# A change to a kernel

A Trainium2 kernel in raw Bass. Each change is traced through the code before it is run; then its result is given, and at the end why.

## The inputs

The reference program's inputs, by name, type and shape:

~~~text
x: float32 [128, 64, 384]
adj: int32 [128, 64, 64]
L0_gnn_W1: float32 [384, 384]
L0_gnn_b1: float32 [384]
L0_gnn_W2: float32 [384, 384]
L0_gnn_b2: float32 [384]
L0_gnn_W3: float32 [384, 384]
L0_gnn_b3: float32 [384]
L0_gnn_W4: float32 [384, 384]
L0_gnn_b4: float32 [384]
L1_gnn_E: float32 [80, 128]
L1_gnn_Wadj: float32 [384, 384]
L1_gnn_badj: float32 [384]
L1_gnn_Wrev: float32 [384, 384]
L1_gnn_brev: float32 [384]
L1_gnn_Wself: float32 [384, 384]
L1_gnn_bself: float32 [384]
L1_gnn_Wr: float32 [384, 128]
L1_gnn_br: float32 [384]
L1_gnn_Wrr: float32 [384, 128]
L1_gnn_brr: float32 [384]
~~~

## The kernel

This version passes the check below. Parts that the changes do not touch are left out, as marked.

~~~python
from contextlib import ExitStack
import concourse.bass as bass
from concourse import mybir
F32 = mybir.dt.float32
F32R = mybir.dt.float32r
F16 = mybir.dt.float16
I32 = mybir.dt.int32
ALU = mybir.AluOpType
ACT = mybir.ActivationFunctionType
AX = mybir.AxisListType
P = 128
GRAPHS, N, D = 128, 64, 384
TILES = 4
W = TILES * P
ST = GRAPHS * N // W
C = D // P
R = 128
REL, REL_REV = 1, 41
EPS = 1e-5
H_SCALE = 64.0
F_SCALE = 1024.0
ATT_SCALE = 1.0 / (28.0 * H_SCALE * H_SCALE)
BIG = 1e9 / ATT_SCALE
LO = 32
J_YZ = 0
J_T = (6, 7, 13)
J_X1 = (8, 9, 11, 12)
J_ADJT = 10
J_ATT = 13
J_AGG = (14, 15, 16, 20, 21, 22)
J_H2T = 17
J_SELF, J_ADJ, J_REV = (25, 26, 29, 34), (23, 27, 30, 35), (24, 28, 31, 39)
J_FT, J_AT = 32, 33
J_HT = 36
N_SELF, N_ADJ, N_REV = (3, 4, 7, 10), (1, 5, 8, 11), (2, 6, 9, 12)
class Turn:
    def __init__(self, it, u):
        self.it, self.u = it, u
    def plus(self, n):
        return Turn(self.it, self.u + n)
    @property
    def par(self):
        return self.u % 2
    @property
    def index(self):
        return self.it * 2 + self.u
    def count(self, per, k):
        return self.it * (2 * per) + (self.u * per + k)
    def dma(self, per, k):
        return (self.it + self.u // 2) * (16 * per) + 16 * k
def wait(eng, sem, value):
    if isinstance(value, int) and value <= 0:
        return
    eng.wait_ge(sem, value)
def build(nc, x, adj, w0, b0, E, w1, b1, Wr, br, Wrr, brr, out):
# ... lines 56 to 60 left out
    with ExitStack() as ctx:
        def sb(name, shape, dt=F32):
            return ctx.enter_context(nc.sbuf_tensor(name, shape, dt))
        def sem(name):
            return ctx.enter_context(nc.semaphore(name))
        bank = [ctx.enter_context(nc.psum_tensor(f"bank{i}", [P, 512], F32)) for i in range(8)]
        def ps(job, n=512):
            return bank[job % 8][:, 0:n]
        names = ("G", "W34T", "W3T", "WadjT", "WrevT", "WselfT")
# ... lines 70 to 81 left out
        rows_b = sb("rows_b", [64, D])
        rows_r = sb("rows_r", [64, D], F32R)
        rank = sb("rank", [64, D], F32R)
        id32 = sb("id32", [P, P])
        id16 = sb("id16", [P, P], F16)
        minus_half = sb("minus_half", [P, TILES])
        xin = sb("xin", [P, 2, TILES, D])
        x1 = sb("x1", [P, 2, TILES, D])
        h = sb("h", [P, TILES, D])
        h_hi = sb("h_hi", [P, 2, TILES, D], F16)
        h_lo = sb("h_lo", [P, 2, TILES, D], F16)
        h2_hi = sb("h2_hi", [P, TILES, D], F16)
        h2_lo = sb("h2_lo", [P, TILES, D], F16)
        hT = sb("hT", [P, C, W])
        hT_hi = sb("hT_hi", [P, C, W], F32R)
        hT_lo = sb("hT_lo", [P, C, W], F32R)
        tT = sb("tT", [P, C, W])
        yz_hi = sb("yz_hi", [P, C, TILES, 2 * P], F32R)
        yz_lo = sb("yz_lo", [P, C, TILES, 2 * P], F32R)
        st6 = sb("st6", [P, 2, TILES, 6])
# ... lines 102 to 109 left out
        edges = sb("edges", [P, TILES, N])
        adj_b = sb("adj_b", [P, 2, TILES, 2 * P], F16)
        deg = sb("deg", [P, 2, TILES])
        ind = sb("ind", [P, 2, TILES])
# ... lines 114 to 128 left out
        zm = sb("zm", [P, TILES, N])
        fsum = sb("fsum", [P, TILES])
        frec = sb("frec", [P, TILES])
        Fn = sb("Fn", [P, TILES, P])
        An = sb("An", [P, TILES, P])
        AT = sb("AT", [P, TILES, P])
        fa_hi = sb("fa_hi", [P, TILES, 2 * P], F16)
        fa_lo = sb("fa_lo", [P, TILES, 2 * P], F16)
        def staged(flat, k):
            return flat[:, k * C * D:(k + 1) * C * D].rearrange("p (c d) -> p c d", c=C)
# ... lines 139 to 150 left out
        ident_ready, consts_ready, zeros_ready = sem("ident_ready"), sem("consts_ready"), sem("zeros_ready")
        prep_dve, prep_full, prep_hi, prep_lo = sem("prep_dve"), sem("prep_full"), sem("prep_hi"), sem("prep_lo")
        yz_full = sem("yz_full")
        hT_full = sem("hT_full")
# ... lines 155 to 170 left out
        s_adjT = sem("s_adjT")
        s_drow = sem("s_drow")
        s_h2T_hi = sem("s_h2T_hi")
        s_agg_hi = sem("s_agg_hi")
        s_sc = sem("s_sc")
        s_exp = sem("s_exp")
        s_zexp = sem("s_zexp")
        s_h = sem("s_h")
        s_h_hi = sem("s_h_hi")
        s_fT_hi = sem("s_fT_hi")
        s_AT = sem("s_AT")
        s_af_hi = sem("s_af_hi")
        v_yz_lo = sem("v_yz_lo")
        v_hT_lo = sem("v_hT_lo")
        v_x1 = sem("v_x1")
        v_st = sem("v_st")
        v_mv = sem("v_mv")
        v_ve = sem("v_ve")
        v_nmr = sem("v_nmr")
# ... lines 190 to 208 left out
        g_rstd0 = sem("g_rstd0")
        g_h_lo = sem("g_h_lo")
        g_hT = sem("g_hT")
        FULL = {"G": 1, "W4T": 4, "b1W2": 7, "bias": 8, "W34T": 9, "W3T": 12, "WrT": 15, "WrrT": 16,
                "WadjT": 17, "WrevT": 20, "rows": 23, "WselfT": 24}
        PREP_BANK = {"G": (0, 1, 2), "W4T": (3, 6, 7), "b1W2": (4,), "bias": (4,), "W34T": (0, 1, 3),
                     "W3T": (2, 5, 6), "WrT": (7,), "WrrT": (4,), "WadjT": (0, 1, 3), "rows": (5,),
                     "WrevT": (2, 6, 7), "WselfT": (3, 4, 5)}
        def prep_bank(name, c=0, n=D):
            return bank[PREP_BANK[name][c]][:, 0:n]
        block = ctx.enter_context(nc.Block())
        def turns(eng, body, last):
            body(Turn(0, 0))
            body(Turn(0, 1))
            with eng.Fori(1, ST // 2 - 1) as it:
                body(Turn(it, 0))
                body(Turn(it, 1))
            body(Turn(ST // 2 - 1, 0))
            last(Turn(ST // 2 - 1, 1))
        def is_last(t, ahead):
            return isinstance(t.it, int) and t.index + ahead >= ST
        @block.sync
        def _(sp):
            def load(t):
                sp.dma_start(xin[:, t.par], x_v[t.index]).then_inc(x_in[t.par], 16)
            def load_adj(t):
                sp.dma_start(adj_i[:, t.par], adj_v[t.index]).then_inc(adj_in[t.par], 16)
            def row(v):
                return v.rearrange("(a d) -> a d", a=1)
            def natural(w):
                return w.rearrange("(c p) d -> p c d", p=P)
            for c in range(C):
                for to, w in ((W1n, W1), (W2n, W2)):
                    sp.dma_start(to[:, c], w[c * P:(c + 1) * P]).then_inc(w12_in[c], 16)
            load(Turn(0, 0))
            sp.dma_start(W4n, natural(W4)).then_inc(w_in["W4"], 16)
            for k in range(2):
                sp.dma_start(relE[:, k:k + 1], E[(REL, REL_REV)[k]].rearrange("(r a) -> r a", a=1),
                             allow_slow_non_contiguous=True).then_inc(c_in, 16)
            for to, v in ((b1c, b0[0]), (b3c, b0[2])):
                sp.dma_start(to[:], v.rearrange("(c p) -> p c", p=P), allow_slow_non_contiguous=True).then_inc(c_in, 16)
            for to, v in ((bias0, b0[2]), (b4bc, b0[3])):
                sp.dma_start(to[:], row(v).broadcast_to([P, D])).then_inc(c_in, 16)
            sp.dma_start(W3n[:], natural(W3)).then_inc(w_in["W3"], 16)
            load_adj(Turn(0, 0))
            load_adj(Turn(0, 1))
            for k, w in enumerate((Wr, Wrr)):
                sp.dma_start(WrN[:, k], w.rearrange("(c p) r -> p c r", p=P)).then_inc(r_in, 16)
            sp.wait_ge(consts_ready, 3)
            for part in (0, LO):
                for k, v in enumerate((br, brr, b1[0], b1[1], b1[2])):
# ... lines 260 to 268 left out
            def turn(t):
                if not is_last(t, 2):
                    sp.wait_ge(g_xb, t.count(4, 4))
                    load(t.plus(2))
                    sp.wait_ge(v_adj, t.count(7, 7))
                    load_adj(t.plus(2))
                for i in range(TILES):
                    wait(sp, v_out, t.count(4, i + 1))
                    sp.dma_start(out_v[t.index][:, i], x1[:, t.par, i]).then_inc(out_sent[t.par], 16)
            turns(sp, turn, turn)
            for par in range(2):
                sp.wait_ge(out_sent[par], 16 * TILES * ST // 2)
        @block.gpsimd
        def _(pool):
            nc.gpsimd.memset(id32[:], 0.0).then_inc(zeros_ready, 1)
            nc.gpsimd.memset(id16[:], 0.0).then_inc(zeros_ready, 1)
            pool.wait_ge(zeros_ready, 2)
            for m in (id32, id16):
                nc.gpsimd.affine_select(out=m[:], in_=m[:], compare_op=ALU.not_equal, fill=1.0, base=0,
                                        pattern=[[-1, P]], channel_multiplier=1).then_inc(ident_ready, 1)
            nc.gpsimd.memset(minus_half[:], -0.5).then_inc(consts_ready, 1)
            nc.gpsimd.memset(relL[:], 0.0).then_inc(consts_ready, 1)
            nc.gpsimd.memset(rows_b[:], 0.0).then_inc(consts_ready, 1)
            for m in (adj_b, Fn, An):
                nc.gpsimd.memset(m[:], 0.0).then_inc(consts_ready, 1)
            nc.gpsimd.memset(dcol[:], 0.0).then_inc(consts_ready, 1)
            pool.wait_ge(consts_ready, 7)
            nc.gpsimd.memset(dcol[:, :, 0:2, 4], 1.0).then_inc(consts_ready, 1)
            def rstd_of(t, ready, signal, ln, part):
                pool.wait_ge(*ready)
                nc.gpsimd.tensor_tensor(rstd[:, ln, part], ve[:, ln, part], minus_half[:, part],
                                        ALU.pow).then_inc(signal, 1)
            def norm0(t):
                wait(pool, s_h_hi, t.count(4, 0))
                rstd_of(t, (v_ve0, t.count(1, 1)), g_rstd0, 0, slice(0, TILES))
                wait(pool, yz_full, t.count(6, -6))
                for i in range(TILES):
                    pool.wait_ge(s_h_hi, t.count(4, i + 1))
                    nc.gpsimd.tensor_tensor(h_lo[:, t.par, i], h[:, i], h_hi[:, t.par, i],
                                            ALU.subtract).then_inc(g_h_lo, 1)
            def add_bias(t):
                wait(pool, out_sent[t.par], t.dma(4, 0))
                pool.wait_ge(x_in[t.par], t.dma(1, 1))
                for i in range(TILES):
                    nc.gpsimd.tensor_tensor(x1[:, t.par, i], xin[:, t.par, i], bias0[:], ALU.add).then_inc(g_xb, 1)
            def join_hT(t):
                for c in range(C):
                    pool.wait_ge(v_hT_lo, t.count(3, c + 1))
                    wait(pool, att_full, t.count(1, 0))
                    nc.gpsimd.tensor_tensor(hT[:, c], hT_hi[:, c].bitcast(F32), hT_lo[:, c].bitcast(F32),
                                            ALU.add).then_inc(g_hT, 1)
            def turn(t):
                if not is_last(t, 1):
                    join_hT(t.plus(1))
                    add_bias(t.plus(1))
                for i in range(TILES):
                    rstd_of(t, (v_ve, t.count(4, i + 1)), g_rstd, 1, slice(i, i + 1))
                if not is_last(t, 2):
                    norm0(t.plus(2))
            pool.wait_ge(consts_ready, 1)
            norm0(Turn(0, 0))
            join_hT(Turn(0, 0))
            norm0(Turn(0, 1))
            pool.wait_ge(prep_full, FULL["rows"])
            pool.wait_ge(prep_dve, 9)
            add_bias(Turn(0, 0))
            turns(pool, turn, turn)
        @block.scalar
        def _(act):
            def norm0(t):
                act.wait_ge(x_in[t.par], t.dma(1, 1))
                act.wait_ge(v_nmr0, t.count(1, 1))
                wait(act, v_h2_lo, t.count(4, -4))
                wait(act, g_h_lo, t.count(4, 0))
                for i in range(TILES):
                    nc.scalar.activation(h[:, i], xin[:, t.par, i], ACT.Relu, bias=nmr[:, 0, i:i + 1],
                                         scale=rstd[:, 0, i:i + 1]).then_inc(s_h, 1)
                for i in range(TILES):
                    act.wait_ge(s_h, t.count(4, i + 1))
                    nc.scalar.activation(h_hi[:, t.par, i], h[:, i], ACT.Copy).then_inc(s_h_hi, 1)
            def copy_hT(t):
                for c in range(C):
                    act.wait_ge(hT_full, t.count(3, c + 1))
                    nc.scalar.activation(hT_hi[:, c], ps(J_HT + c), ACT.Copy).then_inc(s_hT_hi, 1)
            def copy_tT(t, c):
                act.wait_ge(t_full, t.count(3, c + 1))
                nc.scalar.activation(tT[:, c], ps(J_T[c]), ACT.Identity,
                                     bias=tb[:, c:c + 1]).then_inc(s_tT, 1)
            def copy_adjT(t):
                act.wait_ge(v_dcol, t.count(11, 1))
                nc.scalar.activation(adj_b[:, t.par, :, 0:P],
                                     bank[J_ADJT % 8][:].bitcast(F16)[:, 0:W].rearrange("p (t i) -> p t i", t=TILES),
                                     ACT.Copy).then_inc(s_adjT, 1)
            def copy_drow(t):
                act.wait_ge(drow_full, t.count(1, 1))
                nc.scalar.activation(drow[:, t.par], bank[J_ADJT % 8][0:64].bitcast(F16)[:, W:2 * W],
                                     ACT.Copy).then_inc(s_drow, 1)
            def norm1(t, i):
                act.wait_ge(v_nmr, t.count(4, i + 1))
                if i == 0 and not is_last(t, 1):
                    wait(act, g_h_lo, t.plus(1).count(4, 4))
                nc.scalar.activation(h[:, i], x1[:, t.par, i], ACT.Relu, bias=nmr[:, 1, i:i + 1],
                                     scale=rstd[:, 1, i:i + 1]).then_inc(s_h2, 1)
                act.wait_ge(s_h2, t.count(4, i + 1))
                nc.scalar.activation(h2_hi[:, i], h[:, i], ACT.Copy).then_inc(s_h2_hi, 1)
            def copy_scores(t):
                act.wait_ge(att_full, t.count(1, 1))
                for g in range(2):
                    r = slice(g * N, (g + 1) * N)
                    last = nc.scalar.activation(sc[r], bank[J_ATT % 8][r].rearrange("p (t j) -> p t j", t=TILES)[:, :, r],
                                                ACT.Copy)
                last.then_inc(s_sc, 1)
            def exp_scores(t):
                act.wait_ge(v_a, t.count(3, 3))
                nc.scalar.activation(e[:], a[:], ACT.Exp, scale=ATT_SCALE).then_inc(s_exp, 1)
            def exp_fusion(t):
                act.wait_ge(v_f, t.count(8, 5))
                nc.scalar.activation(zx[:], z[:], ACT.Exp).then_inc(s_zexp, 1)
            def copy_fT(t):
                act.wait_ge(fT_full, t.count(1, 1))
                nc.scalar.activation(fa_hi[:, :, 0:P], ps(J_FT).rearrange("p (t i) -> p t i", t=TILES),
                                     ACT.Copy, scale=F_SCALE).then_inc(s_fT_hi, 1)
                act.wait_ge(aT_full, t.count(1, 1))
                nc.scalar.activation(AT[:], ps(J_AT).rearrange("p (t i) -> p t i", t=TILES),
                                     ACT.Copy).then_inc(s_AT, 1)
            def copy_af(t):
                act.wait_ge(af_full, t.count(1, 1))
                nc.scalar.activation(fa_hi[:, :, P:2 * P], ps(J_AT).rearrange("p (t i) -> p t i", t=TILES),
                                     ACT.Copy, scale=F_SCALE).then_inc(s_af_hi, 1)
            def pair(job):
                return bank[job % 8][:].rearrange("p (t i) -> p t i", t=2)
            def turn(t):
                n = t.plus(1)
                more = not is_last(t, 1)
                for k in range(2 * C):
                    act.wait_ge(yz_full, t.count(6, k + 1))
                    nc.scalar.activation(yz_hi[:, k // 2, 2 * (k % 2):2 * (k % 2) + 2], pair(J_YZ + k), ACT.Copy,
                                         scale=1.0 / (H_SCALE * F_SCALE)).then_inc(s_yz_hi, 1)
                if more:
                    copy_tT(n, 0)
                    copy_tT(n, 1)
                norm1(t, 0)
                norm1(t, 1)
                if more:
                    copy_adjT(n)
                norm1(t, 2)
                if more:
                    copy_drow(n)
                    copy_tT(n, 2)
                norm1(t, 3)
                def copy_agg(k):
                    act.wait_ge(agg_full, t.count(6, k + 1))
                    nc.scalar.activation(yz_hi[:, k % C, 2 * (k // C):2 * (k // C) + 2], pair(J_AGG[k]),
                                         ACT.Copy).then_inc(s_agg_hi, 1)
                for k in range(C):
                    copy_agg(k)
                if more:
                    copy_scores(n)
                for c in range(C):
                    act.wait_ge(h2T_full, t.count(3, c + 1))
                    nc.scalar.activation(hT_hi[:, c], ps(J_H2T + c), ACT.Copy).then_inc(s_h2T_hi, 1)
                for k in range(C, 2 * C):
                    copy_agg(k)
                if more:
                    exp_scores(n)
                    exp_fusion(n)
                if not is_last(t, 2):
                    norm0(t.plus(2))
                if more:
                    copy_fT(n)
                    copy_af(n)
                if not is_last(t, 2):
                    copy_hT(t.plus(2))
            def copy_weight(name, chunks=range(C)):
                for c in chunks:
                    act.wait_ge(prep_full, FULL[name] + c)
                    nc.scalar.activation(w_hi[name][:, c], prep_bank(name, c), ACT.Copy).then_inc(prep_hi, 1)
            first = Turn(0, 0)
            copy_weight("G")
            norm0(first)
            copy_hT(first)
            act.wait_ge(prep_dve, 4)
            for c in range(C):
                copy_tT(first, c)
            norm0(Turn(0, 1))
            copy_adjT(first)
            copy_scores(first)
            copy_drow(first)
            copy_weight("W34T", (0,))
            exp_scores(first)
            copy_weight("W34T", (1,))
            exp_fusion(first)
            copy_weight("W34T", (2,))
            copy_weight("W3T")
            copy_weight("WadjT")
            copy_weight("WrevT")
            copy_fT(first)
            copy_weight("WselfT")
            copy_af(first)
            copy_hT(Turn(0, 1))
            turns(act, turn, turn)
        @block.vector
        def _(dve):
            def norm0_stats(t):
                dve.wait_ge(x_in[t.par], t.dma(1, 1))
                for i in range(TILES):
                    nc.vector.bn_stats(st6[:, 0, i], xin[:, t.par, i]).then_inc(v_st0, 1)
                dve.wait_ge(v_st0, t.count(4, 4))
                nc.vector.memset(spacer[:], 0.0)
                for i in range(TILES):
                    nc.vector.bn_aggr(mv[:, 0, i], st6[:, 0, i]).then_inc(v_mv0, 1)
                dve.wait_ge(v_mv0, t.count(4, 4))
                wait(dve, g_rstd0, t.count(1, 0))
                nc.vector.tensor_scalar(ve[:, 0], mv[:, 0, :, 1], EPS, H_SCALE ** -2, ALU.add,
                                        ALU.mult).then_inc(v_ve0, 1)
            def norm0_shift(t):
                dve.wait_ge(g_rstd0, t.count(1, 1))
                wait(dve, s_h, t.count(4, 0))
                nc.vector.scalar_tensor_tensor(out=nmr[:, 0], in0=mv[:, 0, :, 0], scalar=-1.0, in1=rstd[:, 0],
                                               op0=ALU.mult, op1=ALU.mult).then_inc(v_nmr0, 1)
            def split_hT(t, c):
                dve.wait_ge(s_hT_hi, t.count(3, c + 1))
                nc.vector.tensor_tensor(hT_lo[:, c], ps(J_HT + c), hT_hi[:, c].bitcast(F32),
                                        ALU.subtract).then_inc(v_hT_lo, 1)
            def masks(t):
                adj_f = mask[:, 0:TILES]
                dve.wait_ge(adj_in[t.par], t.dma(1, 1))
                nc.vector.tensor_copy(adj_f, adj_i[:, t.par]).then_inc(v_adj, 1)
                dve.wait_ge(v_adj, t.count(7, 1))
                nc.vector.tensor_scalar(mask[:, TILES:], adj_f, -1.0, 1.0, ALU.mult, ALU.add).then_inc(v_adj, 1)
                nc.vector.tensor_scalar(neg[:, 0:TILES], adj_f, -1.0, BIG, ALU.add, ALU.mult).then_inc(v_adj, 1)
                nc.vector.tensor_scalar(neg[:, TILES:], adj_f, -BIG, None, ALU.mult).then_inc(v_adj, 1)
                nc.vector.tensor_reduce(deg[:, 0], adj_f, AX.X, ALU.add).then_inc(v_adj, 1)
                if isinstance(t.it, int) and t.index == 0:
                    dve.wait_ge(consts_ready, 8)
                for g in range(2):
                    r = slice(g * N, (g + 1) * N)
                    nc.vector.tensor_copy(adj_b[r, t.par, :, P + g * N:P + (g + 1) * N],
                                          mask[r, 0:TILES]).then_inc(v_adj, 1)
            def degrees(t):
                def done(k):
                    dve.wait_ge(v_dcol, t.count(11, k))
                adjT = bank[J_ADJT % 8][:].bitcast(F16)[:, 0:W].rearrange("p (t i) -> p t i", t=TILES)
                dve.wait_ge(adjT_full, t.count(1, 1))
                dve.wait_ge(v_adj, t.count(7, 7))
# ... lines 514 to 517 left out
                done(3)
                nc.vector.tensor_scalar(noedge[:], ind[:, 0], -1.0, 1.0, ALU.mult, ALU.add).then_inc(v_dcol, 1)
                nc.vector.reciprocal(rdeg[:], degc[:]).then_inc(v_dcol, 1)
                for half in range(2):
                    nc.vector.tensor_copy(dcol[:, :, half, 0:2],
                                          deg[:].rearrange("p k t -> p t k")).then_inc(v_dcol, 1)
                    nc.vector.tensor_copy(dcol[:, :, half, 2:4],
                                          ind[:].rearrange("p k t -> p t k")).then_inc(v_dcol, 1)
                done(5)
                nc.vector.tensor_scalar(rdeg_h[:, t.par], rdeg[:], 1.0 / H_SCALE, None, ALU.mult).then_inc(v_dcol, 1)
                nc.vector.tensor_tensor(edges[:], mask[:, 0:TILES],
                                        noedge[:].unsqueeze(2).broadcast_to([P, TILES, N]),
                                        ALU.add).then_inc(v_dcol, 1)
            def residual0(t, i):
# ... lines 532 to 541 left out
                nc.vector.tensor_scalar(ve[:, 1, i:i + 1], mv[:, 1, i, 1:2], EPS, H_SCALE ** -2, ALU.add,
                                        ALU.mult).then_inc(v_ve, 1)
            def norm1_shift(t, i):
                dve.wait_ge(g_rstd, t.count(4, i + 1))
                nc.vector.scalar_tensor_tensor(out=nmr[:, 1, i:i + 1], in0=mv[:, 1, i, 0:1], scalar=-1.0,
                                               in1=rstd[:, 1, i:i + 1], op0=ALU.mult, op1=ALU.mult).then_inc(v_nmr, 1)
            def split_h2(t, i):
                dve.wait_ge(s_h2_hi, t.count(4, i + 1))
                nc.vector.tensor_tensor(h2_lo[:, i], h[:, i], h2_hi[:, i], ALU.subtract).then_inc(v_h2_lo, 1)
            def shift_scores(t):
                dve.wait_ge(s_sc, t.count(1, 1))
                nc.vector.tensor_tensor(a[:].rearrange("p (m t) j -> p m t j", m=2),
                                        sc[:].unsqueeze(1).broadcast_to([P, 2, TILES, N]),
                                        mask[:].rearrange("p (m t) j -> p m t j", m=2), ALU.mult).then_inc(v_a, 1)
                dve.wait_ge(v_a, t.count(3, 1))
                nc.vector.tensor_tensor(a[:], a[:], neg[:], ALU.add).then_inc(v_a, 1)
                dve.wait_ge(v_a, t.count(3, 2))
                nc.vector.tensor_reduce(amax[:], a[:], AX.X, ALU.max).then_inc(v_f, 1)
                dve.wait_ge(v_f, t.count(8, 1))
                nc.vector.tensor_tensor(a[:], a[:], amax[:].unsqueeze(2).broadcast_to([P, 2 * TILES, N]),
                                        ALU.subtract).then_inc(v_a, 1)
            def weights(t):
# ... lines 564 to 567 left out
                dve.wait_ge(v_f, t.count(8, 3))
                nc.vector.tensor_tensor(rsd[:], rsum[:, 0:TILES], rdeg[:, 0], ALU.mult).then_inc(v_f, 1)
                dve.wait_ge(v_f, t.count(8, 4))
                nc.vector.tensor_tensor(z[:], e[:, 0:TILES], rsd[:].unsqueeze(2).broadcast_to([P, TILES, N]),
                                        ALU.mult).then_inc(v_f, 1)
                for g in range(2):
                    r = slice(g * N, (g + 1) * N)
                    last = nc.vector.tensor_tensor(An[r, :, r], e[r, TILES:],
                                                   rsum[r, TILES:].unsqueeze(2).broadcast_to([N, TILES, N]),
                                                   ALU.mult)
                last.then_inc(v_An, 1)
            def fusion(t):
                dve.wait_ge(s_zexp, t.count(1, 1))
                nc.vector.tensor_tensor(zm[:], zx[:], edges[:], ALU.mult).then_inc(v_f, 1)
                dve.wait_ge(v_f, t.count(8, 6))
                nc.vector.tensor_reduce(fsum[:], zm[:], AX.X, ALU.add).then_inc(v_f, 1)
                dve.wait_ge(v_f, t.count(8, 7))
                nc.vector.reciprocal(frec[:], fsum[:]).then_inc(v_f, 1)
                dve.wait_ge(v_f, t.count(8, 8))
                for g in range(2):
                    r = slice(g * N, (g + 1) * N)
                    last = nc.vector.tensor_tensor(Fn[r, :, r], zm[r],
                                                   frec[r].unsqueeze(2).broadcast_to([N, TILES, N]), ALU.mult)
                last.then_inc(v_Fn, 1)
            def split_fa(t, job, hi_ready, part, signal):
                dve.wait_ge(hi_ready, t.count(1, 1))
                nc.vector.scalar_tensor_tensor(out=fa_lo[:, :, part], in0=ps(job).rearrange("p (t i) -> p t i", t=TILES),
                                               scalar=F_SCALE, in1=fa_hi[:, :, part], op0=ALU.mult,
                                               op1=ALU.subtract).then_inc(signal, 1)
            def result(t, i):
                result_self(t, i)
                result_adj(t, i)
                result_rev(t, i)
            def result_self(t, i):
                y = x1[:, t.par, i]
                dve.wait_ge(out_full, t.count(12, N_SELF[i]))
                nc.vector.scalar_tensor_tensor(out=y, in0=ps(J_SELF[i], D), scalar=1.0 / H_SCALE, in1=y,
                                               op0=ALU.mult, op1=ALU.add).then_inc(v_out_step, 1)
            def result_adj(t, i):
                y = x1[:, t.par, i]
                dve.wait_ge(out_full, t.count(12, N_ADJ[i]))
                dve.wait_ge(v_out_step, t.count(8, 2 * i + 1))
                nc.vector.scalar_tensor_tensor(out=y, in0=ps(J_ADJ[i], D), scalar=rdeg_h[:, t.par, 0, i:i + 1], in1=y,
                                               op0=ALU.mult, op1=ALU.add).then_inc(v_out_step, 1)
            def result_rev(t, i):
                y = x1[:, t.par, i]
                dve.wait_ge(out_full, t.count(12, N_REV[i]))
                dve.wait_ge(v_out_step, t.count(8, 2 * i + 2))
                nc.vector.scalar_tensor_tensor(out=y, in0=ps(J_REV[i], D), scalar=rdeg_h[:, t.par, 1, i:i + 1], in1=y,
                                               op0=ALU.mult, op1=ALU.add).then_inc(v_out, 1)
            def split_yz(t, k):
                dve.wait_ge(s_yz_hi, t.count(6, k + 1))
                part = slice(2 * (k % 2), 2 * (k % 2) + 2)
                nc.vector.scalar_tensor_tensor(out=yz_lo[:, k // 2, part],
                                               in0=bank[(J_YZ + k) % 8][:].rearrange("p (t i) -> p t i", t=2),
                                               scalar=1.0 / (H_SCALE * F_SCALE), in1=yz_hi[:, k // 2, part].bitcast(F32),
                                               op0=ALU.mult, op1=ALU.subtract).then_inc(v_yz_lo, 1)
            def split_agg(t, k):
                dve.wait_ge(s_agg_hi, t.count(6, k + 1))
                part = slice(2 * (k // C), 2 * (k // C) + 2)
                nc.vector.tensor_tensor(yz_lo[:, k % C, part], bank[J_AGG[k] % 8][:].rearrange("p (t i) -> p t i", t=2),
                                        yz_hi[:, k % C, part].bitcast(F32), ALU.subtract).then_inc(v_agg_lo, 1)
            def split_h2T(t, c):
                dve.wait_ge(s_h2T_hi, t.count(3, c + 1))
                nc.vector.tensor_tensor(hT_lo[:, c], ps(J_H2T + c), hT_hi[:, c].bitcast(F32),
                                        ALU.subtract).then_inc(v_h2T_lo, 1)
            def turn(t):
                n, m = t.plus(1), t.plus(2)
                more, more2 = not is_last(t, 1), not is_last(t, 2)
                for k in range(2 * C):
                    split_yz(t, k)
                if more:
                    masks(n)
                if more2:
                    norm0_stats(m)
                residual0(t, 0)
                norm1_shift(t, 0)
                residual0(t, 1)
                split_h2(t, 0)
                norm1_shift(t, 1)
                if more:
                    degrees(n)
                split_h2(t, 1)
                residual0(t, 2)
                norm1_shift(t, 2)
                residual0(t, 3)
                split_h2(t, 2)
                norm1_shift(t, 3)
                split_h2(t, 3)
                for k in range(C):
                    split_agg(t, k)
                for c in range(C):
                    split_h2T(t, c)
                for k in range(C, 2 * C):
                    split_agg(t, k)
                if more:
                    shift_scores(n)
                if more:
                    weights(n)
                result(t, 0)
                if more:
                    fusion(n)
                if more2:
                    norm0_shift(m)
                result(t, 1)
                result(t, 2)
                if more:
                    split_fa(n, J_FT, s_fT_hi, slice(0, P), v_fT_lo)
                result_self(t, 3)
                result_adj(t, 3)
                if more:
                    split_fa(n, J_AT, s_af_hi, slice(P, 2 * P), v_af_lo)
                if more2:
                    split_hT(m, 0)
                result_rev(t, 3)
                if more2:
                    split_hT(m, 1)
                    split_hT(m, 2)
            def split_weight(name, chunks=range(C)):
                for c in chunks:
                    dve.wait_ge(prep_hi, names.index(name) * C + c + 1)
                    nc.vector.tensor_tensor(w_lo[name][:, c], prep_bank(name, c), w_hi[name][:, c].bitcast(F32),
                                            ALU.subtract).then_inc(prep_lo, 1)
            first = Turn(0, 0)
            norm0_stats(first)
            norm0_shift(first)
            split_weight("G")
            for c in range(C):
                dve.wait_ge(prep_full, FULL["W4T"] + c)
                nc.vector.tensor_copy(W4T[:, c], prep_bank("W4T", c)).then_inc(prep_dve, 1)
            dve.wait_ge(prep_full, FULL["b1W2"])
            nc.vector.tensor_scalar(tb[:], prep_bank("b1W2", n=C), H_SCALE, None, ALU.mult).then_inc(prep_dve, 1)
            masks(first)
            for c in range(C):
                split_hT(first, c)
            dve.wait_ge(c_in, 16 * 6)
            dve.wait_ge(consts_ready, 8)
            nc.vector.tensor_copy(b3m[:], b3c[:].unsqueeze(2).broadcast_to([P, C, P])).then_inc(prep_dve, 1)
            for k in range(2):
                nc.vector.tensor_copy(relL[:, k, k:k + LO + 1:LO],
                                      relE[:, k:k + 1].broadcast_to([P, 2])).then_inc(prep_dve, 1)
            nc.vector.tensor_tensor(bias0[:], bias0[:], b4bc[:], ALU.add).then_inc(prep_dve, 1)
            norm0_stats(Turn(0, 1))
            norm0_shift(Turn(0, 1))
            degrees(first)
            dve.wait_ge(prep_full, FULL["bias"])
            dve.wait_ge(prep_dve, 8)
            nc.vector.tensor_tensor(bias0[:], prep_bank("bias"), bias0[:], ALU.add).then_inc(prep_dve, 1)
            shift_scores(first)
            split_weight("W34T", (0,))
            weights(first)
            split_weight("W34T", (1,))
            fusion(first)
            split_weight("W34T", (2,))
            split_weight("W3T")
# ... lines 723 to 735 left out
            dve.wait_ge(prep_dve, 12)
            nc.vector.tensor_scalar(rows[:], rows[:], H_SCALE, None, ALU.mult).then_inc(prep_dve, 1)
            dve.wait_ge(prep_dve, 13)
            nc.vector.tensor_copy(rows_r[:], rows[:]).then_inc(prep_dve, 1)
# ... lines 740 to 745 left out
        def _(pe):
            def chunk(c):
                return slice(c * P, (c + 1) * P)
            def group(to, products):
                for k, (lhsT, rhs) in enumerate(products):
                    last = nc.tensor.matmul(to, lhsT, rhs, start=(k == 0), stop=(k == len(products) - 1))
                return last
            def three(l_hi, l_lo, r_hi, r_lo):
                return [(l_hi, r_hi), (l_hi, r_lo), (l_lo, r_hi)]
            def hT_job(t):
                pe.wait_ge(s_h, t.count(4, 4))
                for c in range(C):
                    for i in range(TILES):
                        last = nc.tensor.transpose(ps(J_HT + c)[:, chunk(i)], h[:, i, chunk(c)], id32[:])
                    last.then_inc(hT_full, 1)
            def t_job(t, c):
                if c == 0:
                    pe.wait_ge(v_hT_lo, t.count(3, 3))
                g = [three(w_hi["G"][:, d, chunk(c)], w_lo["G"][:, d, chunk(c)], hT_hi[:, d], hT_lo[:, d])
                     for d in range(C)]
                group(ps(J_T[c]), sum(g, [])).then_inc(t_full, 1)
            def adjT_job(t):
                pe.wait_ge(v_adj, t.count(7, 7))
                to = bank[J_ADJT % 8][:].bitcast(F16)
                for i in range(TILES):
                    last = nc.tensor.transpose(to[:, chunk(i)], adj_b[:, t.par, i, P:2 * P], id16[:])
                last.then_inc(adjT_full, 1)
            def drow_job(t):
                pe.wait_ge(v_dcol, t.count(11, 11))
                pe.wait_ge(s_adjT, t.count(1, 1))
                to = bank[J_ADJT % 8][:].bitcast(F16)
                for i in range(TILES):
                    last = nc.tensor.transpose(to[:, W + i * P:W + (i + 1) * P],
                                               dcol[:, i].rearrange("p a b -> p (a b)"), id16[:])
                last.then_inc(drow_full, 1)
            def att_job(t):
                pe.wait_ge(s_tT, t.count(3, 3))
                pe.wait_ge(g_hT, t.count(3, 3))
                for i in range(TILES):
                    last = group(ps(J_ATT)[:, chunk(i)], [(tT[:, c, chunk(i)], hT[:, c, chunk(i)]) for c in range(C)])
                last.then_inc(att_full, 1)
            def fT_job(t):
                pe.wait_ge(v_Fn, t.count(1, 1))
                for i in range(TILES):
                    last = nc.tensor.transpose(ps(J_FT)[:, chunk(i)], Fn[:, i], id32[:])
                last.then_inc(fT_full, 1)
                for i in range(TILES):
                    last = nc.tensor.transpose(ps(J_AT)[:, chunk(i)], An[:, i], id32[:])
                last.then_inc(aT_full, 1)
            def af_job(t):
                pe.wait_ge(s_AT, t.count(1, 1))
                for i in range(TILES):
                    last = group(ps(J_AT)[:, chunk(i)], [(Fn[:, i], AT[:, i])])
                last.then_inc(af_full, 1)
            def x1_job(t, i):
                y, zz = slice(0, P), slice(P, 2 * P)
                g = [three(yz_hi[:, c, i, part], yz_lo[:, c, i, part], w_hi[w][:, c], w_lo[w][:, c])
                     for w, part in (("W3T", y), ("W34T", zz)) for c in range(C)]
                group(ps(J_X1[i], D), sum(g, [])).then_inc(x1_full, 1)
            def self_job(t, i):
                g = [three(hT_hi[:, c, chunk(i)], hT_lo[:, c, chunk(i)], w_hi["WselfT"][:, c], w_lo["WselfT"][:, c])
                     for c in range(C)]
                group(ps(J_SELF[i], D), sum(g, [(drow[:, t.par, chunk(i)], rank[:])])).then_inc(out_full, 1)
            def neighbours_job(i, job, part, w):
                g = [three(yz_hi[:, c, i, part], yz_lo[:, c, i, part], w_hi[w][:, c], w_lo[w][:, c]) for c in range(C)]
                group(ps(job, D), sum(g, [])).then_inc(out_full, 1)
            def adj_job(i):
                neighbours_job(i, J_ADJ[i], slice(0, P), "WadjT")
            def rev_job(i):
                neighbours_job(i, J_REV[i], slice(P, 2 * P), "WrevT")
            def yz_job(t, k):
                for half in range(2):
                    i, c = 2 * (k % 2) + half, k // 2
                    last = group(ps(J_YZ + k)[:, half * 2 * P:(half + 1) * 2 * P],
                                 three(h_hi[:, t.par, i, chunk(c)], h_lo[:, t.par, i, chunk(c)],
                                       fa_hi[:, i], fa_lo[:, i]))
                last.then_inc(yz_full, 1)
            def agg_job(t, k):
                for half in range(2):
                    i, c = 2 * (k // C) + half, k % C
                    last = group(ps(J_AGG[k])[:, half * 2 * P:(half + 1) * 2 * P],
                                 [(h2_hi[:, i, chunk(c)], adj_b[:, t.par, i]),
                                  (h2_lo[:, i, chunk(c)], adj_b[:, t.par, i])])
                last.then_inc(agg_full, 1)
            def turn(t):
                n, m = t.plus(1), t.plus(2)
                more, more2 = not is_last(t, 1), not is_last(t, 2)
                pe.wait_ge(v_fT_lo, t.count(1, 1))
                pe.wait_ge(v_af_lo, t.count(1, 1))
                pe.wait_ge(g_h_lo, t.count(4, 4))
                for k in range(2 * C):
                    if k == 2:
                        wait(pe, v_out, t.count(4, 0))
                    if k >= 4 and more:
                        pe.wait_ge(v_hT_lo, n.count(3, k - 3))
                    yz_job(t, k)
                if more:
                    t_job(n, 0)
                    t_job(n, 1)
# ... lines 845 to 903 left out
            def transposed(name, natural_w):
                for c in range(C):
                    for o in range(C):
                        last = nc.tensor.transpose(prep_bank(name, c)[:, chunk(o)], natural_w[:, o, chunk(c)], id32[:])
                    last.then_inc(prep_full, 1)
            def W34_job(c):
                group(prep_bank("W34T", c), [(W3n[:, o, chunk(c)], W4T[:, o]) for o in range(C)]).then_inc(prep_full, 1)
            first = Turn(0, 0)
            for o in range(C):
# ... lines 913 to 932 left out
            pe.wait_ge(prep_dve, 5)
            group(prep_bank("bias"), [(b3m[:, o], W4T[:, o]) for o in range(C)]).then_inc(prep_full, 1)
            att_job(first)
            drow_job(first)
            pe.wait_ge(w_in["W3"], 16)
            for c in range(C):
                group(prep_bank("W34T", c), [(W3n[:, o, chunk(c)], W4T[:, o]) for o in range(C)]).then_inc(prep_full, 1)
            pe.wait_ge(s_drow, 1)
            pe.wait_ge(s_sc, 1)
# ... lines 942 to 954 left out
            transposed("WrevT", W2n)
            group(prep_bank("rows")[0:64], [(relL[:, k], WrTs[:, k]) for k in range(2)]).then_inc(prep_full, 1)
            pe.wait_ge(prep_lo, 12)
            fT_job(first)
# ... lines 959 to 965 left out
INPUTS = ("x", "adj", "L0_gnn_W1", "L0_gnn_b1", "L0_gnn_W2", "L0_gnn_b2", "L0_gnn_W3", "L0_gnn_b3", "L0_gnn_W4",
          "L0_gnn_b4", "L1_gnn_E", "L1_gnn_Wadj", "L1_gnn_badj", "L1_gnn_Wrev", "L1_gnn_brev", "L1_gnn_Wself",
          "L1_gnn_bself", "L1_gnn_Wr", "L1_gnn_br", "L1_gnn_Wrr", "L1_gnn_brr")
def kernel(**inputs):
# ... lines 970 to 974 left out
    for name in INPUTS:
        v = np.ascontiguousarray(inputs[name])
        arrays[f"in_{name}"] = v
        d[name] = nc.dram_tensor(f"in_{name}", v.shape, mybir.dt.from_np(v.dtype), kind="ExternalInput").ap()
    out = nc.dram_tensor("out", (GRAPHS, N, D), F32, kind="ExternalOutput").ap()
# ... lines 980 to 987 left out
~~~

## The check

Each version is built for the chip and then run in the instruction-level simulator with its race detector on. The run must end, and the outputs must be finite and agree with the reference within bounds. A version can fail by a data race, a semaphore race, a deadlock, NaN or inf, wrong values, a read of memory that it has not written, or a refusal by the build. The simulator fills memory that was never written with NaN and refuses most reads of bytes that still belong to an earlier tile. The race detector takes semaphore waits and drains, with what follows from them, as order. Queue order serves between TensorE's matmuls and transposes, except in the row-tile case below; on another engine it does not order a compute instruction's write after an earlier compute instruction's read, whatever the distance. It also counts as data races, when nothing orders them, two engines on one PSUM bank and 32-partition quadrant, reads included; two matmuls from different row tiles of one tiling mode into one bank and quadrant; and two Pool instructions in which different Q7 cores both read or both write the same 16 partitions, the cores being counted from each operand's start partition. A wait on an engine's compute instruction covers its earlier compute instructions. Most reads of SBUF or PSUM bytes last written under another tensor's name are refused, padding included.

## Change 1, to the kernel above

~~~diff
--- before.py
+++ after.py
@@ -88,8 +88,7 @@
         xin = sb("xin", [P, 2, TILES, D])
         x1 = sb("x1", [P, 2, TILES, D])
         h = sb("h", [P, TILES, D])
-        h_hi = sb("h_hi", [P, 2, TILES, D], F16)
-        h_lo = sb("h_lo", [P, 2, TILES, D], F16)
+        h_parts = sb("h_parts", [P, 2, TILES, 2, D], F16)
         h2_hi = sb("h2_hi", [P, TILES, D], F16)
         h2_lo = sb("h2_lo", [P, TILES, D], F16)
         hT = sb("hT", [P, C, W])
@@ -177,6 +176,7 @@
         s_zexp = sem("s_zexp")
         s_h = sem("s_h")
         s_h_hi = sem("s_h_hi")
+        s_h_lo = sem("s_h_lo")
         s_fT_hi = sem("s_fT_hi")
         s_AT = sem("s_AT")
         s_af_hi = sem("s_af_hi")
@@ -225,6 +225,8 @@
                 body(Turn(it, 1))
             body(Turn(ST // 2 - 1, 0))
             last(Turn(ST // 2 - 1, 1))
+        def graph(g):
+            return slice(g * N, (g + 1) * N)
         def is_last(t, ahead):
             return isinstance(t.it, int) and t.index + ahead >= ST
         @block.sync
@@ -289,23 +291,25 @@
             nc.gpsimd.memset(minus_half[:], -0.5).then_inc(consts_ready, 1)
             nc.gpsimd.memset(relL[:], 0.0).then_inc(consts_ready, 1)
             nc.gpsimd.memset(rows_b[:], 0.0).then_inc(consts_ready, 1)
-            for m in (adj_b, Fn, An):
+            for m in (adj_b, An):
                 nc.gpsimd.memset(m[:], 0.0).then_inc(consts_ready, 1)
             nc.gpsimd.memset(dcol[:], 0.0).then_inc(consts_ready, 1)
-            pool.wait_ge(consts_ready, 7)
+            pool.wait_ge(consts_ready, 6)
             nc.gpsimd.memset(dcol[:, :, 0:2, 4], 1.0).then_inc(consts_ready, 1)
             def rstd_of(t, ready, signal, ln, part):
                 pool.wait_ge(*ready)
                 nc.gpsimd.tensor_tensor(rstd[:, ln, part], ve[:, ln, part], minus_half[:, part],
                                         ALU.pow).then_inc(signal, 1)
             def norm0(t):
-                wait(pool, s_h_hi, t.count(4, 0))
+                wait(pool, s_h_hi, t.count(2, 0))
                 rstd_of(t, (v_ve0, t.count(1, 1)), g_rstd0, 0, slice(0, TILES))
-                wait(pool, yz_full, t.count(6, -6))
-                for i in range(TILES):
-                    pool.wait_ge(s_h_hi, t.count(4, i + 1))
-                    nc.gpsimd.tensor_tensor(h_lo[:, t.par, i], h[:, i], h_hi[:, t.par, i],
+            def low_h(t):
+                pool.wait_ge(s_h_hi, t.count(2, 2))
+                pool.wait_ge(hT_full, t.count(3, 3))
+                for g in range(2):
+                    nc.gpsimd.tensor_tensor(h[graph(g)], h[graph(g)], h_parts[graph(g), t.par, :, g],
                                             ALU.subtract).then_inc(g_h_lo, 1)
+                    pool.wait_ge(g_h_lo, t.count(2, g + 1))
             def add_bias(t):
                 wait(pool, out_sent[t.par], t.dma(4, 0))
                 pool.wait_ge(x_in[t.par], t.dma(1, 1))
@@ -319,6 +323,7 @@
                                             ALU.add).then_inc(g_hT, 1)
             def turn(t):
                 if not is_last(t, 1):
+                    low_h(t.plus(1))
                     join_hT(t.plus(1))
                     add_bias(t.plus(1))
                 for i in range(TILES):
@@ -327,6 +332,7 @@
                     norm0(t.plus(2))
             pool.wait_ge(consts_ready, 1)
             norm0(Turn(0, 0))
+            low_h(Turn(0, 0))
             join_hT(Turn(0, 0))
             norm0(Turn(0, 1))
             pool.wait_ge(prep_full, FULL["rows"])
@@ -339,13 +345,17 @@
                 act.wait_ge(x_in[t.par], t.dma(1, 1))
                 act.wait_ge(v_nmr0, t.count(1, 1))
                 wait(act, v_h2_lo, t.count(4, -4))
-                wait(act, g_h_lo, t.count(4, 0))
+                wait(act, s_h_lo, t.count(2, 0))
                 for i in range(TILES):
                     nc.scalar.activation(h[:, i], xin[:, t.par, i], ACT.Relu, bias=nmr[:, 0, i:i + 1],
                                          scale=rstd[:, 0, i:i + 1]).then_inc(s_h, 1)
-                for i in range(TILES):
-                    act.wait_ge(s_h, t.count(4, i + 1))
-                    nc.scalar.activation(h_hi[:, t.par, i], h[:, i], ACT.Copy).then_inc(s_h_hi, 1)
+                act.wait_ge(s_h, t.count(4, 4))
+                for g in range(2):
+                    nc.scalar.activation(h_parts[graph(g), t.par, :, g], h[graph(g)], ACT.Copy).then_inc(s_h_hi, 1)
+            def place_low_h(t):
+                act.wait_ge(g_h_lo, t.count(2, 2))
+                for g in range(2):
+                    nc.scalar.activation(h_parts[graph(1 - g), t.par, :, g], h[graph(g)], ACT.Copy).then_inc(s_h_lo, 1)
             def copy_hT(t):
                 for c in range(C):
                     act.wait_ge(hT_full, t.count(3, c + 1))
@@ -366,7 +376,7 @@
             def norm1(t, i):
                 act.wait_ge(v_nmr, t.count(4, i + 1))
                 if i == 0 and not is_last(t, 1):
-                    wait(act, g_h_lo, t.plus(1).count(4, 4))
+                    wait(act, s_h_lo, t.plus(1).count(2, 2))
                 nc.scalar.activation(h[:, i], x1[:, t.par, i], ACT.Relu, bias=nmr[:, 1, i:i + 1],
                                      scale=rstd[:, 1, i:i + 1]).then_inc(s_h2, 1)
                 act.wait_ge(s_h2, t.count(4, i + 1))
@@ -407,6 +417,7 @@
                 if more:
                     copy_tT(n, 0)
                     copy_tT(n, 1)
+                    place_low_h(n)
                 norm1(t, 0)
                 norm1(t, 1)
                 if more:
@@ -450,7 +461,7 @@
             act.wait_ge(prep_dve, 4)
             for c in range(C):
                 copy_tT(first, c)
-            norm0(Turn(0, 1))
+            place_low_h(first)
             copy_adjT(first)
             copy_scores(first)
             copy_drow(first)
@@ -460,6 +471,7 @@
             exp_fusion(first)
             copy_weight("W34T", (2,))
             copy_weight("W3T")
+            norm0(Turn(0, 1))
             copy_weight("WadjT")
             copy_weight("WrevT")
             copy_fT(first)
@@ -500,7 +512,7 @@
                 nc.vector.tensor_scalar(neg[:, TILES:], adj_f, -BIG, None, ALU.mult).then_inc(v_adj, 1)
                 nc.vector.tensor_reduce(deg[:, 0], adj_f, AX.X, ALU.add).then_inc(v_adj, 1)
                 if isinstance(t.it, int) and t.index == 0:
-                    dve.wait_ge(consts_ready, 8)
+                    dve.wait_ge(consts_ready, 7)
                 for g in range(2):
                     r = slice(g * N, (g + 1) * N)
                     nc.vector.tensor_copy(adj_b[r, t.par, :, P + g * N:P + (g + 1) * N],
@@ -584,10 +596,9 @@
                 dve.wait_ge(v_f, t.count(8, 7))
                 nc.vector.reciprocal(frec[:], fsum[:]).then_inc(v_f, 1)
                 dve.wait_ge(v_f, t.count(8, 8))
-                for g in range(2):
-                    r = slice(g * N, (g + 1) * N)
-                    last = nc.vector.tensor_tensor(Fn[r, :, r], zm[r],
-                                                   frec[r].unsqueeze(2).broadcast_to([N, TILES, N]), ALU.mult)
+                for half in range(2):
+                    last = nc.vector.tensor_tensor(Fn[:, :, half * N:(half + 1) * N], zm[:],
+                                                   frec[:].unsqueeze(2).broadcast_to([P, TILES, N]), ALU.mult)
                 last.then_inc(v_Fn, 1)
             def split_fa(t, job, hi_ready, part, signal):
                 dve.wait_ge(hi_ready, t.count(1, 1))
@@ -701,7 +712,7 @@
             for c in range(C):
                 split_hT(first, c)
             dve.wait_ge(c_in, 16 * 6)
-            dve.wait_ge(consts_ready, 8)
+            dve.wait_ge(consts_ready, 7)
             nc.vector.tensor_copy(b3m[:], b3c[:].unsqueeze(2).broadcast_to([P, C, P])).then_inc(prep_dve, 1)
             for k in range(2):
                 nc.vector.tensor_copy(relL[:, k, k:k + LO + 1:LO],
@@ -816,9 +827,12 @@
             def yz_job(t, k):
                 for half in range(2):
                     i, c = 2 * (k % 2) + half, k // 2
-                    last = group(ps(J_YZ + k)[:, half * 2 * P:(half + 1) * 2 * P],
-                                 three(h_hi[:, t.par, i, chunk(c)], h_lo[:, t.par, i, chunk(c)],
-                                       fa_hi[:, i], fa_lo[:, i]))
+                    to, hi, lo = (v.rearrange("p (m t) -> p m t", m=2) for v in (
+                        ps(J_YZ + k)[:, half * 2 * P:(half + 1) * 2 * P], fa_hi[:, i], fa_lo[:, i]))
+                    for g in range(2):
+                        r = graph(g)
+                        last = group(to[:, :, r], [(h_parts[:, t.par, i, g, chunk(c)], hi[:, :, r]),
+                                                   (h_parts[r, t.par, i, g, chunk(c)], lo[r, :, r])])
                 last.then_inc(yz_full, 1)
             def agg_job(t, k):
                 for half in range(2):
@@ -832,7 +846,7 @@
                 more, more2 = not is_last(t, 1), not is_last(t, 2)
                 pe.wait_ge(v_fT_lo, t.count(1, 1))
                 pe.wait_ge(v_af_lo, t.count(1, 1))
-                pe.wait_ge(g_h_lo, t.count(4, 4))
+                pe.wait_ge(s_h_lo, t.count(2, 2))
                 for k in range(2 * C):
                     if k == 2:
                         wait(pe, v_out, t.count(4, 0))
~~~

### Trace

**Step 1. Inventory, in diff order.**
- `h_hi`, `h_lo` become `h_parts [P,2,TILES,2,D]` F16; bytes per partition go from 2·6144 to 12288, so no growth.
- New semaphore `s_h_lo`; helper `graph(g)`.
- Pool: the memset of `Fn` goes; `consts_ready` waits 7→6 here and 8→7 on DVE.
- Pool `norm0`: only rstd; its `yz_full` and per-tile `s_h_hi` waits go. New `low_h` subtracts in place in `h`; `g_h_lo` is now 2 a turn.
- ACT `norm0`: `s_h_hi` is 2 a turn, waits `s_h_lo`. New `place_low_h`; the wait in `norm1` changes; the prologue's `norm0(Turn(0,1))` moves behind `copy_weight("W3T")`.
- DVE `fusion`: both column halves of `Fn` are written.
- PE `yz_job`: two matmuls per graph, one with K=64; `turn` waits `s_h_lo`.

**Step 2. Is the arithmetic equal?** DVE writes `Fn[p,t,half*64+j] = zm[p,t,j]*frec[p,t]` on all 128 partitions, both halves. Its transpose holds, in column n of graph g, the column F_g[n,:] in rows 0..63 and again in rows 64..127. `af_job` computes sum over k of `Fn[k,m]*AT[k,n]`. `An` still has zeroed off-blocks, so k stays in n's graph, and the product is duplicated over the row halves too.

For g=0, `h_parts[:, par, i, 0]` has hi in partitions 0..63 and graph 0's low part in 64..127. The K=128 matmul with `hi[:, :, 0:64]` gives (hi+lo)·fa_hi; the K=64 one, `h_parts[r,...,g]` with `lo[r,:,r]`, gives hi·fa_lo. Those are the three old products. g=1 mirrors it. Values agree.

**Step 3. Is everything read also written?** `Fn` columns 0..127 are written by DVE before `v_Fn`, which `fT_job` awaits. `h_parts[graph(g),par,:,g]` comes from ACT `norm0`, and `[graph(1-g),par,:,g]` from `place_low_h`. Those four blocks fill the tensor for that parity.

**Step 4. Constants count.** Increments: minus_half 1, relL 2, rows_b 3, adj_b 4, An 5, dcol 6, then the dcol ones 7. Waits 6 and 7 match; SP's wait for 3 still names relL and rows_b.

**Step 5. Is `low_h` ordered around `h`?** It waits `s_h_hi` 2 (ACT has written and copied `h`) and `hT_full` 3 (the transposes have read it). ACT then waits `g_h_lo` 2 in `place_low_h`. For turn 1 the numbers are 4, 6, 4. The next writer, `norm1(t,0)`, waits `s_h_lo` for t+1, which closes the reads by ACT itself and, through `g_h_lo`, Pool and PE. `norm0(t)` waits `s_h_lo` 2t and `v_h2_lo` 4t−4. In the last turn no later low part exists, and the previous `place_low_h` was already waited for in `norm1` one turn before.

**Step 6. Q7 cores.** The g=1 instruction starts at partition 64, so cores 0..3 serve 64..127, where 128-partition instructions use cores 4..7. Can it meet a neighbour unordered? Before it stands `pool.wait_ge(g_h_lo, t.count(2, 1))`, covering g=0 and everything earlier; after it stands the wait for count 2, ahead of `join_hT`. The Trainium skill's GPSIMD reference asks for such a completion wait where a Pool instruction reads partitions that a different core wrote in the preceding one. Both sides are fenced.

**Step 7. Waits lost with Pool's old `norm0`.**
- SP reloads `xin[par]` after `g_xb` of t. ACT `norm0(t)` reads must precede: `add_bias(t)` now follows `low_h(t)`, which waits `s_h_hi`. This holds for Turn(0,0) and Turn(0,1) also.
- `rstd[:,0]` rewrite: `s_h_hi` 2·t covers ACT's reads for t−1; `v_ve0` covers DVE's.
- `rstd[:,1]` rewrite in turn t: `v_ve` comes after DVE's `split_h2` of t−1, which waited `s_h2_hi`, behind ACT's reads. The last turn is included.
- The `yz_full` wait protected Pool's write of `h_lo`. ACT writes it now, and ACT waits `yz_full` 6 at the head of each turn before `place_low_h(t+1)` and `norm0(t+2)`.

**Step 8. Deadlock.** Steady turn t: ACT `place_low_h(t+1)` needs Pool `low_h(t+1)`, first in Pool's turn t, which needs `s_h_hi` and `hT_full` of t+1, made in turn t−1. Pool reaches it after `norm0(t+1)`'s rstd, fed by DVE in turn t−1. No edge points forward.

Prologue: Pool does rstd(0), `low_h(0)`, join, rstd(1); ACT does `norm0(0)`, copy_hT, copy_tT, `place_low_h(0)`. `low_h(0)` needs `hT_full` 3, which ACT's copy_hT needs too. The moved `norm0(Turn(0,1))` needs `v_nmr0` 2, which DVE gives before `degrees(first)`. PE's `hT_job(Turn(0,1))` lies in omitted lines; ACT's matching `copy_hT` is after WselfT, and those jobs share banks 4 and 5, so an early job is unlikely, though not visible.

**Step 9. Operands.** ACT reads partitions 0..63 and writes 64..127, and the reverse; each operand has one start partition and a plain dim 0. The Trainium skill's activation page does not forbid different starts. Pool touches SBUF only. PE's lhsT and rhs both start at partition 0 or both at 64. Output `[128,2,64]` stays in one bank.

**Step 10. PSUM bits.** Order in one bank: start K=128 into g=0 columns, K=64 accumulate, start K=128 into g=1 columns, K=64 accumulate, then the other half. Each start clears the bank's bits, but the earlier group is finished, and its data stay, as the PSUM page of the Trainium skill says. Sums survive.

**Step 11. Row tiles.** The K=64 matmul for g=0 is row tile 0, that for g=1 is row tile 64: one tiling mode, one bank, all four quadrants. Is that a collision? Between them always stands the K=128 matmul of the next group, using all rows in another mode. The check's exception names different row tiles of one mode; tile 0 to full array and full array to tile 64 are queue ordered, and the order carries through. `self_job` already places a K=64 product beside K=128 ones in a bank. If the detector took the two half-row matmuls pairwise without the one between, it would report B.

**Step 12. Weighing.** No wait count, coverage or product was found broken. The riskiest new access is the pair of half-row matmuls into one bank, closed by the full-row `(h_parts[:, t.par, i, g, chunk(c)], hi[:, :, r])` between them; next is the in-place `low_h`, closed by `pool.wait_ge(hT_full, t.count(3, 3))`. The forecast is a pass, with a race over row tiles as the main alternative.

Verdict before the run: it passes the check (chance of passing: 77 in 100).

### Result

The version failed with a data race.

~~~text
PsumBankConflict: PSUM bank conflict (core 0): PE WRITE(bank0) and the earlier PE WRITE(bank0) both use PSUM bank 0, partitions 0-31, and nothing orders them: the earlier instruction is PE instruction #168 and engine PE is only synchronized with PE instructions through #154. PSUM collision: two Tensor Engine matmuls from different row tiles (stationary operands at SBUF partitions 0 and 64, tiling mode 64x128) write the same PSUM bank quadrant (partitions 0-127 and 0-127) without ordering. The PE array runs different row tiles of one tiling mode concurrently; on trn2 this is NRT error 1004 (PSUM_COLLISION) at 4 or more fp32 columns per matmul and silently wrong sums at 1-2 columns.
Prior Instruction I-2884 :  PE Matmult out=[dt.float32@bank0_set:[[512, 128], [128, 2], [1, 64]]] in=[dt.float16@fa_lo_set:[[1024, 64], [128, 2], [1, 64]], dt.float16@h_parts_set:[[6144, 64], [1, 128]]] start_tensor_calc=False stop_tensor_calc=True tile_size=(64, 128) tile_position=(0, 0) 
Current Instruction I-2886 :  PE Matmult out=[dt.float32@bank0_set+64:[[512, 128], [128, 2], [1, 64]]] in=[dt.float16@fa_lo_set+65600:[[1024, 64], [128, 2], [1, 64]], dt.float16@h_parts_set+393600:[[6144, 64], [1, 128]]] start_tensor_calc=False stop_tensor_calc=True tile_size=(64, 128) tile_position=(64, 0) 
~~~

## Trying a fix

The message names two PE matmuls into bank 0, both of tiling mode 64x128 over partitions 0-127. I-2884 has tile position (0, 0). I-2886 has (64, 0) and the output offset 64. They are the second products of `yz_job` for g=0 and g=1: the change's line `(h_parts[r, t.par, i, g, chunk(c)], lo[r, :, r])` starts its operands at partition 0 or 64. PE had synchronized with itself only through #154, before #168. Step 11 saw the pair but trusted the full-row matmul between them. Queue order does not serve across row tiles of one tiling mode that write one bank and quadrant, and that matmul adds no wait. A repair needs one row tile for both graphs. The full 128 rows suit, since the new `Fn` repeats each graph's `fa_lo` rows in the other half. A wait between the pairs would be needed for every half and k.

~~~diff
--- before.py
+++ after.py
@@ -833,5 +833,5 @@
                         r = graph(g)
                         last = group(to[:, :, r], [(h_parts[:, t.par, i, g, chunk(c)], hi[:, :, r]),
-                                                   (h_parts[r, t.par, i, g, chunk(c)], lo[r, :, r])])
+                                                   (h_parts[:, t.par, i, g, chunk(c)], lo[:, :, r])])
                 last.then_inc(yz_full, 1)
             def agg_job(t, k):
~~~

Every matmul of `yz_job` now uses all 128 rows, so no two row tiles of mode 64x128 meet in a bank. The second product becomes (hi+lo)·fa_lo, adding the tiny lo·lo term, which belongs to the exact product. All rows of `fa_lo` and `h_parts` are written, and no count or space changes. The remaining risk is a hidden fault in a later turn, such as in the reworked waits around `h`, or in the moved `norm0(Turn(0, 1))`. Chance of passing: 86 in 100.

The patched version passed the check.

The run confirms that with both products of `yz_job` on all 128 rows no race is reported and the values agree; the patched version was not run on a chip. The patch cures the fault: no half-row tile is left in `yz_job`, and no wait was added. One row tile for both graphs is not the only possible repair, as "A repair needs one row tile for both graphs" has it: semaphore waits between half-row products of different row tiles would order them too. The change keeps its two matmuls per graph and its doubled `Fn`. What it gives up is the half-row form of the second product, which now also holds the small low-by-low term.

## Why change 1 failed

The deciding rule stands in the check's text and in the message: two row tiles of one mode may not write one bank and quadrant without order, and queue order does not supply it. The PSUM page gives the hazard behind it: different row tiles may not access one bank at the same time, and software has to keep them apart. Disjoint columns do not help, because the rule goes by bank and quadrant. The kernel before the change used 128-row products here, so `yz_job` had no two row tiles to keep apart.

On a chip the result is unclear (not run). The page measured error 1004 for such tiles at 4 or more columns, and these write 128. Neither it nor the message says whether a full-array matmul in between keeps them apart.

The trace in hindsight. Step 11 went wrong. It found the pair, its mode and its bank, then closed it with "tile 0 to full array and full array to tile 64 are queue ordered, and the order carries through". That chaining was assumed. The check says queue order serves "except in the row-tile case below", and that applies to the pair whatever matmul stands between them on the queue. The step even stated the outcome, "it would report B", but step 12 left it as the alternative to a pass.

The comparison with `self_job` did not help either. Its K=64 product, `drow` with `rank`, always starts at partition 0, and in the kernel before the change no printed matmul has operands that start at partition 64. Recounted, the semaphore totals in steps 4 and 5 hold (7 increments of `consts_ready`; 4, 6 and 4 for turn 1), and the products in step 2 agree. The duplicated rows that step 2 worked out are also what lets the patched version use all 128 rows.

To carry over. When a change slices a matmul's contraction rows by partition range, list the row tile and mode of every matmul into each PSUM bank and quadrant. Two different row tiles of one mode that write the same bank and quadrant need an order from a semaphore wait or a drain under this check, even with a full-array matmul queued between them and disjoint columns.
